# A change to a kernel

A Trainium2 kernel in raw Bass. Each change is traced through the code before it is run; then its result is given, and at the end why.

## The inputs

From the reference program:

~~~python
kernel_name = 'mk_gnn_ffn_d1_gnn_r16_8a17b1'
~~~

The reference program's inputs, by name, type and shape:

~~~text
x: float32 [6250, 256]
src: int32 [100000]
dst: int32 [100000]
L0_gnn_W_in: float32 [256, 256]
L0_gnn_b_in: float32 [256]
L0_gnn_Wl: float32 [4, 256, 256]
L0_gnn_bl: float32 [4, 256]
L0_gnn_Wg: float32 [4, 256, 256]
L0_gnn_bg: float32 [4, 256]
L0_gnn_gamma: float32 [4, 256]
L0_gnn_beta: float32 [4, 256]
L0_ffn_Wr: float32 [256, 8]
L0_ffn_br: float32 [8]
L0_ffn_W1: float32 [8, 256, 512]
L0_ffn_b1: float32 [8, 512]
L0_ffn_W2: float32 [8, 512, 256]
L0_ffn_b2: float32 [8, 256]
L0_ffn_gamma: float32 [256]
L0_ffn_beta: float32 [256]
~~~

## The kernel

This version passes the check below. Parts that the changes do not touch are left out, as marked.

~~~python
import concourse.bass as bass
from concourse import mybir
from contextlib import ExitStack
F32 = mybir.dt.float32
F16 = mybir.dt.float16
BF16 = mybir.dt.bfloat16
F8 = mybir.dt.float8e4
I32 = mybir.dt.int32
I16 = mybir.dt.int16
U32 = mybir.dt.uint32
U16 = mybir.dt.uint16
U8 = mybir.dt.uint8
# ... lines 13 to 15 left out
ds = bass.ds
P = 128
N = 6250
NE = 100000
D = 256
KC = D // P
T = -(-N // P)
# ... lines 23 to 38 left out
MG = 4
MLOOP = (T - 1) // (2 * MG)
XT = 2 * MG
PLANES = 3
# ... lines 43 to 48 stand in the diff
FC = FF // P
PADDST = (T + 1) * P - P // 2 + 8
EPS = 1e-5
# ... lines 52 to 56 left out
SUP = RING
GR = LOOP + 1
ZSCALE = 1024.0
# ... lines 60 to 66 stand in the diff
class Steps:
    def __init__(self, eng, sem):
        self.eng, self.sem, self.base, self.k = eng, sem, 0, 0
    def at(self, base):
        self.base, self.k = base, 0
    def done(self, ins):
        ins.then_inc(self.sem, 1)
        self.k += 1
    def wait(self):
        self.eng.wait_ge(self.sem, self.base + self.k)
    def hold(self):
        hold(self.eng, self.sem, self.base + self.k)
def build(nc, x, src, dst, W_in, b_in, Wl, bl, Wg, bg, gamma, beta, Wr, br, W1, b1, W2, b2, fgamma, fbeta, out):
    assert all(e * DIV >> 11 == e // LANES for e in range(P)) and 2 * PARTS <= 24 and 2 * PAIRS == T - 1
    assert RING * LOOP == T - 1 and 2 * MG * MLOOP == T - 1 and NB <= 2 * 512 and FIELDS <= 10
    A = nc.dram_tensor("adjacency", [T, P, T, P // 4], I32).ap()
    AG = nc.dram_tensor("adjacency_general", [FIELDS * PK, PLANES, P, T, P], BF16).ap()
    ctx = ExitStack()
    with ctx:
        def sb(name, shape, dt=F32):
            return ctx.enter_context(nc.sbuf_tensor(name, shape, dt))
        def sem(name):
            return ctx.enter_context(nc.semaphore(name))
        tab = sb("tab", [P, 2 * T, 2 * D], F16)
        tabf = tab[:, :, :].rearrange("p t f -> p (t f)").bitcast(F32)
        X = tabf[:, 0:T * D].rearrange("p (t f) -> p t f", f=D)
# ... lines 93 to 114 left out
        before = scratch(T)
# ... lines 116 to 137 left out
        region = sb("region", [P, RW])
        at[0] = 0
        def work(*shape):
            words = 1
            for k in shape:
                words *= k
            return part(region, words, RW)
        hot_s = work(SLOTS * WP // 2).bitcast(BF16).rearrange("p (j s) -> p j s", s=WP)
        hot_a = work(WIN * P // 2).bitcast(F16).rearrange("p (s j) -> p s j", j=WIN)
        at[0] = 0
        ghot_s = work(WIN * W // 2).bitcast(BF16).rearrange("p (j s) -> p j s", s=W)
        ghot_d = work(WIN * P // 2).bitcast(F16).rearrange("p (s j) -> p s j", j=WIN)
        gwords = work(W).bitcast(I32)
        gmasked = work(PLANES * W).bitcast(I32).rearrange("p (k s) -> p k s", s=W)
        LW = 2 * LAYERS * KC * D + 2 * D
        later = sb("later", [P, LW])
        Wx = later[:, 0:LAYERS * KC * D].bitcast(F16).rearrange("p (a l k f) -> p a l k f", a=2, l=LAYERS, k=KC)
        Wg_s = later[:, LAYERS * KC * D:2 * LAYERS * KC * D].rearrange("p (k f) -> p k f", f=D)
# ... lines 156 to 164 left out
        hot_b = part(later, WIN * P // 2, LW).bitcast(F16).rearrange("p (s j) -> p s j", j=WIN)
        hot_d = [hot_a, hot_b]
        at[0] = 0
        Abuf = work((RING + 1) * T * P // 4)
        A_s = Abuf.bitcast(F8).rearrange("p (a m s) -> p a m s", m=T, s=P)
# ... lines 170 to 176 stand in the diff
        at[0] -= (RING + 1) * D
        gT = region[:, at[0]:at[0] + RING * SUPW].rearrange("p (b n) -> p b n", n=SUPW)
        gx = Abuf[:, 0:2 * TOP * FC * SUPW].bitcast(F16).rearrange("p (b a f n) -> p b a f n", b=2, a=2, n=SUPW)
# ... lines 180 to 187 stand in the diff
        xnb = sb("xnb", [P, D])
        xnT = sb("xnT", [P, KC, P])
        iota = sb("iota", [P, P], F16)
# ... lines 191 to 197 stand in the diff
        one_b = sb("one_b", [P, 1], BF16)
        zero_b = sb("zero_b", [P, P], BF16)
        tile_base = sb("tile_base", [P, T])
# ... lines 201 to 204 left out
        Win_s = sb("Win_s", [P, KC, D])
# ... lines 206 to 229 left out
        bound = sb("bound", [P, LAYERS])
# ... lines 231 to 236 left out
        wbound = sb("wbound", [P, LAYERS])
# ... lines 238 to 246 left out
        drel = [sb(f"drel{b}", [P, WIN], F16) for b in range(2)]
# ... lines 248 to 255 left out
        Wr_s = sb("Wr_s", [P, KC, EX])
        br_s = sb("br_s", [1, EX])
        mcol = sb("mcol", [P, KC])
        ra = sb("ra", [1, 12, EX])
        rscal = sb("rscal", [1, 3, 4])
        topi = sb("topi", [1, EX], U32)
        topw = sb("topw", [P, TOP])
        b1_s = sb("b1_s", [P, TOP, FC])
# ... lines 264 to 270 stand in the diff
        edges_in = sem("edges_in")
        wts_in = sem("wts_in")
        x0_in = sem("x0_in")
        x_in = [sem(f"x_in{c}") for c in range(MLOOP)]
        const_set = sem("const_set")
        pool_step = sem("pool_step")
        dve_setup = sem("dve_setup")
# ... lines 278 to 285 left out
        words_ready = sem("words_ready")
        masks_ready = sem("masks_ready")
        staged = sem("staged")
# ... lines 289 to 295 left out
        g_words = sem("g_words")
        g_masked = sem("g_masked")
        g_staged = sem("g_staged")
# ... lines 299 to 310 left out
        xnT_done = sem("xnT_done")
        xnT_copied = sem("xnT_copied")
        in_mm = sem("in_mm")
        h0_ready = sem("h0_ready")
        h0_summed = sem("h0_summed")
        hi0_ready = sem("hi0_ready")
        tab_ready = sem("tab_ready")
        hsum_ready = sem("hsum_ready")
        dve_start = sem("dve_start")
        mean_done = sem("mean_done")
        mean_copied = sem("mean_copied")
        ctx_done = sem("ctx_done")
        a_in = [sem(f"a_in{a}") for a in range(RING + 1)]
        plane_in = sem("plane_in")
        plane_used = sem("plane_used")
        agg_done = sem("agg_done")
        lo_ready = sem("lo_ready")
# ... lines 328 to 335 stand in the diff
        wscale_set = sem("wscale_set")
        whi_done = sem("whi_done")
        wx_ready = sem("wx_ready")
# ... lines 339 to 396 left out
        OUT_PER = [16 * (LOOP + 1), 16 * LOOP, 16 * LOOP]
        def spans(f):
            return f * PK, min(PK, T - f * PK)
        def tiles(eng, step, n0):
            step(n0, 0, 0, RING)
            with eng.Fori(0, LOOP) as i:
                for a in range(RING):
                    step(n0 + (i * RING + a + 1), i * RING + a + 1, i, a)
        def rows(t):
# ... lines 406 to 411 stand in the diff
                    step(i * RING + u, i, u, P)
            step(T - 1, LOOP, 0, LAST)
        def columns_all(step):
            step(0, 0, 0)
            for i in range(MLOOP):
                for k in range(1, 2 * MG + 1):
                    step(i * (2 * MG) + k, k, i)
        def every_word(eng, step):
            with eng.Fori(0, T) as m:
                with eng.Fori(0, FIELDS) as g:
# ... lines 422 to 425 left out
        def layers(eng, one):
            one(0, 0, False)
            with eng.Fori(1, LAYERS - 1) as l:
                one(l, l * T, False)
            one(LAYERS - 1, (LAYERS - 1) * T, True)
        @block.sync
        def _(sp):
            full = (CH - 1) * P * P
            rest = (NE - full) // P
# ... lines 435 to 440 left out
            for raw, v in ((raw_dst, dst), (raw_src, src)):
                sp.dma_start(raw[:, 0:CH - 1, :], v[0:full].rearrange("(k r e) -> r k e", r=P, e=P)).then_inc(edges_in, 16)
                sp.dma_start(raw[0:rest, CH - 1, :],
                             v[full:full + rest * P].rearrange("(r e) -> r e", e=P)).then_inc(edges_in, 16)
                sp.dma_start(raw[rest:rest + 1, CH - 1, 0:NE - full - rest * P],
                             v[full + rest * P:NE].rearrange("(r e) -> r e", r=1)).then_inc(edges_in, 16)
# ... lines 447 to 450 left out
            for c in range(MLOOP):
                t, n = 1 + c * XT, XT if c < MLOOP - 1 else XT - 1
                sp.dma_start(X[:, t:t + n, :], x[t * P:(t + n) * P, :].rearrange("(t p) f -> p t f", p=P)).then_inc(x_in[c], 16)
            sp.dma_start(X[0:LAST, T - 1, :], x[(T - 1) * P:N, :]).then_inc(x_in[MLOOP - 1], 16)
# ... lines 455 to 460 left out
            def write(h, m0, width):
                sp.wait_ge(staged, m0 + width + 1)
                sp.dma_start(A[:, :, ds(m0, width), :].rearrange("t p m s -> p t (m s)"),
                             stage32[h][:, :, 0:width, :].rearrange("p t m s -> p t (m s)")).then_inc(a_written[h], 16)
            with sp.Fori(0, MLOOP) as i:
                for h in range(2):
                    write(h, i * (2 * MG) + h * MG, MG)
            write(0, T - 1, 1)
            sp.wait_ge(a_written[0], 16 * (MLOOP + 2))
            sp.wait_ge(a_written[1], 16 * (MLOOP + 1))
            def layer_weights():
                sp.dma_start(bg_s, bg.rearrange("(o l) f -> o l f", o=1).to_broadcast([P, LAYERS, D])).then_inc(wl_in, 16)
                sp.dma_start(Wl_s, Wl.rearrange("l (k p) f -> p l k f", p=P)).then_inc(wl_in, 16)
# ... lines 474 to 488 stand in the diff
                    for k in range(PLANES):
                        sp.dma_start(AG[ds(g * PK, PK), k, :, ds(m, 1), :].rearrange("t p m s -> p t (m s)"),
# ... lines 491 to 495 left out
                with sp.Fori(0, LAYERS) as l:
                    with sp.Fori(0, T) as t:
                        with sp.Fori(0, PLANES) as k:
                            hold(sp, plane_used, (l * T + t) * PLANES + k + 1)
                            sp.dma_start(AG_s[:, 0, :, :].rearrange("p m s -> p (m s)"),
                                         AG[ds(t, 1), ds(k, 1), :, :, :].rearrange("o q p m s -> (o q p) (m s)")
# ... lines 502 to 509 left out
            for a in range(TOP):
                e = sp.value_load(topi[0:1, a:a + 1], min_val=0, max_val=EX - 1)
                chosen.append(e)
                sp.dma_start(W1_s[:, a * KC:(a + 1) * KC, :],
                             W1[ds(e, 1), :, :].rearrange("o (k p) f -> p (o k) f", p=P)).then_inc(w1_in[a], 16)
                sp.dma_start(b1_s[:, a, :], b1[ds(e, 1), :].rearrange("o (p c) -> (o p) c", c=FC)).then_inc(w1_in[a], 16)
            for a, e in enumerate(chosen):
                sp.dma_start(b2_s[:, a, :], b2[ds(e, 1), :].to_broadcast([P, D])).then_inc(b2_in, 16)
            for a, e in enumerate(chosen):
                sp.dma_start(W2_s[:, a, :, :], W2[ds(e, 1), :, :].rearrange("o (p c) f -> p (o c) f", c=FC)).then_inc(w2_in, 16)
            def store(t, i, u, r):
                sp.wait_ge(out_ready, t + SUP + 1)
                sp.dma_start(out[ds(t * P, r), :], xb[0:r, u, :]).then_inc(out_out[u], 16)
# ... lines 523 to 526 left out
        def _(pool):
# ... lines 528 to 533 left out
            own.done(nc.gpsimd.memset(ident[:], 0.0))
# ... lines 535 to 537 left out
            nc.gpsimd.affine_select(out=ident[:], in_=ident[:], compare_op=ALU.not_equal, fill=1.0, base=0,
                                    pattern=[[-1, P]], channel_multiplier=1).then_inc(const_set, 1)
            nc.gpsimd.affine_select(out=valid[:, T - 1:T], in_=valid[:, T - 1:T], compare_op=ALU.is_ge, fill=0.0,
                                    base=LAST - 1, pattern=[[0, 1]], channel_multiplier=-1).then_inc(const_set, 1)
            nc.gpsimd.iota(iota[:], pattern=[[1, P]], base=0, channel_multiplier=0,
                           allow_small_or_imprecise_dtypes=True).then_inc(const_set, 1)
            nc.gpsimd.iota(iota_w[:], pattern=[[1, W]], base=0, channel_multiplier=0,
                           allow_small_or_imprecise_dtypes=True).then_inc(const_set, 1)
            nc.gpsimd.iota(tile_base[:], pattern=[[P, T]], base=0, channel_multiplier=0,
                           allow_small_or_imprecise_dtypes=True).then_inc(const_set, 1)
            nc.gpsimd.iota(group_base[:], pattern=[[W, FIELDS]], base=0, channel_multiplier=0,
                           allow_small_or_imprecise_dtypes=True).then_inc(const_set, 1)
            nc.gpsimd.memset(mean_w[:], 1.0 / N).then_inc(const_set, 1)
            nc.gpsimd.memset(ones[:], 1.0).then_inc(const_set, 1)
            nc.gpsimd.memset(ones_b[:], 1.0).then_inc(const_set, 1)
            nc.gpsimd.memset(one_b[:], 1.0).then_inc(const_set, 1)
            nc.gpsimd.memset(zero_b[:], 0.0).then_inc(const_set, 1)
# ... lines 555 to 561 stand in the diff
            tiles3(pool, again)
            def rsqrt(t):
                r = rows(t)
                hold(pool, fvar_ready, t + 1)
                nc.gpsimd.tensor_scalar(sd[0:r, :], mv[0:r, 1:2], EPS, 1.0, ALU.add, ALU.mult).then_inc(pool_ffn, 1)
                hold(pool, pool_ffn, t + 1)
# ... lines 568 to 571 left out
        def _(dve):
# ... lines 573 to 576 left out
            dve.sem_inc(u_ready, RING)
            dve.sem_inc(x1_ready, RING)
            dve.sem_inc(g_masked, 1)
# ... lines 580 to 587 stand in the diff
            own.done(v.reduce_max(block_max[:], rawf[:], AX))
            dve.wait_ge(const_set, CONSTS)
            for k in range(CH):
# ... lines 591 to 605 left out
            own.done(v.tensor_tensor(stepf[:], odd, even, ALU.subtract))
# ... lines 607 to 640 left out
            def relative(m):
                start = dve.value_load(starts[0:1, m:m + 1], min_val=0, max_val=COLS - WIN)
                v.tensor_scalar(drel[m % 2][:], dstf[:, ds(start, WIN)], tile_base[:, m:m + 1], None,
                                ALU.subtract).then_inc(drel_ready, 1)
# ... lines 645 to 651 left out
            def hots(m, k, i):
# ... lines 653 to 659 left out
                for at, j in enumerate(slots):
                    if m > 1:
                        dve.wait_ge(hot_used, freed(m, j))
                    v.tensor_scalar(hot_s[:, j, :], iota_w[:, 0:WP], src_col[:, ds(first_block[0] + j, 1)],
                                    src_w[:, ds(first_block[0] + j, 1)], ALU.is_equal, ALU.mult).then_inc(hot_ready, 1)
                    if m == 0 and at == 0:
                        hot_rows(0)
                    if at == 1:
                        dve.wait_ge(x_in[i] if k else x0_in, 32 if k and i == MLOOP - 1 else 16)
# ... lines 669 to 687 left out
            def mask(m, a):
                dve.wait_ge(words_ready, m + 2)
                dve.wait_ge(staged, m + 1)
# ... lines 691 to 711 left out
            dve.wait_ge(deg_done, MG + 1 + T + 1)
# ... lines 713 to 717 left out
            def general():
                def word(n, m, g):
# ... lines 720 to 728 left out
                    dve.wait_ge(g_words, n + 2)
                    dve.wait_ge(g_staged, n + 1)
# ... lines 731 to 762 left out
            def low(n, to, h, at, made):
                dve.wait_ge(made, n + 1)
                v.scalar_tensor_tensor(out=tab[:, to, D:2 * D], in0=h, scalar=c_write[:, ds(at, 1)],
                                       in1=tab[:, to, 0:D], op0=ALU.mult, op1=ALU.subtract).then_inc(tab_ready, 1)
# ... lines 767 to 774 left out
            dve.wait_ge(h0_summed, 1)
            own.done(v.tensor_copy(hsum[:], bank[5][:, D:2 * D]))
            own.wait()
            dve.wait_ge(tab_ready, T)
# ... lines 779 to 785 left out
            v.scalar_tensor_tensor(out=wbound[:], in0=wmax[:, LAYERS:], scalar=-1.0, in1=wmax[:, 0:LAYERS],
                                   op0=ALU.mult, op1=ALU.max).then_inc(wmax_set, 1)
            dve.wait_ge(wsum_done, 1)
            own.done(v.tensor_scalar(wbound[:], bank[6][:, 0:LAYERS], 1e-30, 1.0 / SPAN, ALU.max, ALU.mult))
            own.wait()
            v.reciprocal(wscale[:], wbound[:]).then_inc(wscale_set, 1)
# ... lines 792 to 800 left out
            dve.sem_inc(wx_ready, 1)
# ... lines 802 to 814 left out
            def normal(t):
                end_own.at(t * CE + 2)
                dve.wait_ge(std2_ready, t + 1)
                end_own.done(v.reciprocal(rstd_all[:, ds(t, 1)], sd2[:]))
                end_own.wait()
                end_own.done(v.tensor_scalar(Zg, H[:, t, :], mv_all[:, t, 0:1], rstd_all[:, ds(t, 1)],
                                             ALU.subtract, ALU.mult))
                end_own.wait()
                add_rows(t, Zg).then_inc(xsum, 1)
            def one(l, n0, last):
                here, there = ((l + 1) & 1) * T, (l & 1) * T
                first = isinstance(l, int) and l == 0
# ... lines 827 to 830 left out
                start_own.hold()
                def step(n, t, i, a):
                    tile_own.at(n * CT)
                    tile_own.done(v.tensor_tensor(hs, tab[:, here + t, 0:D], tab[:, here + t, D:2 * D], ALU.add))
                    dve.wait_ge(lo_ready, n + 1)
                    tile_own.done(v.tensor_tensor(acc_s, acc[a][:, 0:D], lo_f[:, a, :], ALU.add))
                    tile_own.wait()
                    tile_own.done(v.tensor_scalar(Q, acc_s, c_read[:, ds(t, 1)], None, ALU.mult))
                    tile_own.wait()
                    v.scalar_tensor_tensor(out=U[:, 0, :], in0=hs, scalar=c_own[:, ds(t, 1)], in1=Q, op0=ALU.mult,
                                           op1=ALU.add).then_inc(u_ready, 1)
# ... lines 842 to 849 stand in the diff
                                        apply_absolute_value=True).then_inc(scan_done, 1)
                    if late:
                        normal(t - 1)
                    dve.wait_ge(mm_done, n + 1)
                    tile_own.done(v.scalar_tensor_tensor(out=Z, in0=bank[4][:, 0:D], scalar=c_back[:, ds(n, 1)],
# ... lines 855 to 857 left out
                    tile_own.hold()
                    tile_own.done(v.bn_stats(st[:], Zn))
                    tile_own.hold()
# ... lines 861 to 864 left out
                    tile_own.done(v.tensor_scalar(Z, Zn, mv[:, 0:1], rs[:], ALU.subtract, ALU.mult))
# ... lines 866 to 871 left out
                    if not last:
# ... lines 873 to 877 left out
                    v.tensor_tensor(H[:, t, :], hf, xb[:, u, :], ALU.add).then_inc(x1_ready, 1)
# ... lines 879 to 882 left out
                if not last:
                    dve.wait_ge(tab_ready, (l + 2) * T)
                    dve.sem_inc(hsum_ready, 1)
                if first:
                    dve.wait_ge(scan_done, 2 * LOOP + 2)
# ... lines 888 to 936 left out
            def choose(a):
                e = dve.value_load(topi[0:1, a:a + 1], min_val=0, max_val=EX - 1)
                v.tensor_copy(e_sel[:, a, :].unsqueeze(2), e_tab[:, :, ds(e, 1)]).then_inc(sel_ready, 1)
            def xf_low(t):
                i, u, r = t // SUP, t % SUP, rows(t)
                dve.wait_ge(xfT_copied, t + 1)
                v.scalar_tensor_tensor(out=xfT[:, i % 2, 1, :, u * P:u * P + r], in0=T3[3 + u % 2][:, :, 0:r],
                                       scalar=ZSCALE, in1=xfT[:, i % 2, 0, :, u * P:u * P + r], op0=ALU.mult,
                                       op1=ALU.subtract).then_inc(xfT_split, 1)
# ... lines 946 to 961 left out
            def w1_low(a):
                for k in range(a * KC, (a + 1) * KC):
                    dve.wait_ge(w1_high, k + 1)
                    v.scalar_tensor_tensor(out=W1x[:, 1, k, :], in0=W1_s[:, k, :], scalar=e_sel[:, a, 0:1],
                                           in1=W1x[:, 0, k, :], op0=ALU.mult, op1=ALU.subtract).then_inc(w1_split, 1)
            def w2_low(a):
                dve.wait_ge(w2_high, a + 1)
                v.scalar_tensor_tensor(out=W2x[:, 1, a, :, :], in0=W2_s[:, a, :, :], scalar=e_sel[:, a, 1:2],
                                       in1=W2x[:, 0, a, :, :], op0=ALU.mult, op1=ALU.subtract).then_inc(w2_split, 1)
            def g_low(i, f):
                q, w = i * TOP * FC + f, in_group(i) * P if in_group(i) == SUP else LAST
                dve.wait_ge(g_high, q + 1)
                v.scalar_tensor_tensor(out=gx[:, i % 2, 1, f, 0:w], in0=gT[:, q % RING, 0:w],
                                       scalar=g_scale[:, f // FC:f // FC + 1], in1=gx[:, i % 2, 0, f, 0:w], op0=ALU.mult,
                                       op1=ALU.subtract).then_inc(g_split, 1)
# ... lines 977 to 1016 left out
            def b2_rows():
# ... lines 1018 to 1024 left out
                rest = b2c[few]
                for k in range(3):
                    own.done(v.tensor_copy(b2_part[few, k, :], rest))
                    own.wait()
                    if k < 2:
                        own.done(v.tensor_tensor(b2_rest[few, k, :], rest, b2_part[few, k, :], ALU.subtract))
                        own.wait()
                        rest = b2_rest[few, k, :]
# ... lines 1033 to 1074 left out
            for i in range(GR + 1):
                ffn(i)
        @block.scalar
# ... lines 1078 to 1086 stand in the diff
                    act.wait_ge(deg_done, m + 1)
                for f in sorted(range(PARTS), key=lambda f: f % 4):
                    n = min(LANES, P - f * LANES)
                    if f < 4:
                        hold(act, masks_ready, m * 4 + f + 1)
# ... lines 1092 to 1097 stand in the diff
                a.activation(X[:, t, :], bank[7][:, 0:D], ACT.Copy).then_inc(h0_ready, 1)
            def extract(m, k, i):
                act.wait_ge(xvar_ready, m + 1)
                a.activation(xsd[:], xmv[:, 1:2], ACT.Sqrt, bias=eps_c[:]).then_inc(xstd_ready, 1)
                if k:
                    act.wait_ge(xnT_done, m)
                    a.activation(xnT[:], T3[4], ACT.Copy).then_inc(xnT_copied, 1)
                    unpack(m - 1, k - 1, i)
                hold(act, xscale_ready, m + 1)
# ... lines 1107 to 1109 left out
                act.wait_ge(hot_used, (m + 1) * WIN)
                for half in range(2):
                    ins = a.activation(words[:, k % 2, half * HALFP:(half + 1) * HALFP],
# ... lines 1113 to 1121 stand in the diff
            def general():
                act.wait_ge(a_written[0], 16 * (MLOOP + 2))
                act.wait_ge(a_written[1], 16 * (MLOOP + 1))
                def word(n, m, g):
                    act.wait_ge(g_used, (n + 1) * COLS + WIN)
                    act.wait_ge(g_masked, n + 1)
                    for half in range(2):
                        ins = a.activation(gwords[:, half * HALF:(half + 1) * HALF], bank[half][:, 0:HALF], ACT.Copy)
                    ins.then_inc(g_words, 1)
# ... lines 1131 to 1133 left out
                    ins = a.activation(gstage, gmasked, ACT.Copy)
                    ins.then_inc(g_staged, 1)
# ... lines 1136 to 1142 left out
            def high(n, to, h, at, asked, done):
                act.wait_ge(asked, n + 1)
                a.activation(tab[:, to, 0:D], h, ACT.Copy, scale=c_write[:, ds(at, 1)]).then_inc(done, 1)
            act.wait_ge(a_written[0], 16 * (MLOOP + 2))
            act.wait_ge(a_written[1], 16 * (MLOOP + 1))
            act.wait_ge(scales_set, 1)
            with act.Fori(0, T // SEVEN) as i:
# ... lines 1150 to 1155 stand in the diff
            act.wait_ge(wx_ready, 1)
            def spread(t):
                act.wait_ge(var2_ready, t + 1)
# ... lines 1159 to 1174 stand in the diff
                    a.activation(sd[:], mv[:, 1:2], ACT.Sqrt, bias=eps_c[:]).then_inc(std_ready, 1)
                    if not last:
                        high(n, there + t, hf, n + T, h_ready, hi_ready)
                    if isinstance(l, int) and l == 0 and s == 0:
                        act.wait_ge(scan_done, i * 2 + 2)
                        for b, w in enumerate((W1, W2)):
                            a.dma_start(scan_s[b], w.rearrange("e a b -> (e a b)").rearrange("(c p f) -> c p f", p=P, f=SCAN)[
                                ds(i, 1), :, :].rearrange("o p f -> (o p) f")).then_inc(scan_in[b], 16)
                tiles(act, step, n0)
                if last:
                    spread(T - 1)
            layers(act, one)
            act.wait_ge(xmean_done, 1)
            a.activation(mcol[:], bank[5][:, 0:KC], ACT.Copy).then_inc(xmean_copied, 1)
# ... lines 1189 to 1194 left out
            def xf_high(t):
                i, u, r = t // SUP, t % SUP, rows(t)
                act.wait_ge(xfT_done, t + 1)
                a.activation(xfT[:, i % 2, 0, :, u * P:u * P + r], T3[3 + u % 2][:, :, 0:r], ACT.Copy,
# ... lines 1199 to 1212 left out
            def w1_high_part(e):
                act.wait_ge(sel_ready, e + 1)
                act.wait_ge(w1_in[e], 32)
                for k in range(e * KC, (e + 1) * KC):
                    a.activation(W1x[:, 0, k, :], W1_s[:, k, :], ACT.Copy, scale=e_sel[:, e, 0:1]).then_inc(w1_high, 1)
            def w2_high_part(e):
                act.wait_ge(w2_in, 16 * TOP)
                a.activation(W2x[:, 0, e, :, :], W2_s[:, e, :, :], ACT.Copy, scale=e_sel[:, e, 1:2]).then_inc(w2_high, 1)
# ... lines 1221 to 1253 left out
        def _(pe):
            mm = nc.tensor.matmul
            pe.sem_inc(g_used, WIN)
            pe.sem_inc(agg_done, RING)
            pe.sem_inc(g_deg, 1)
            pe.sem_inc(plane_used, 1)
            pe.sem_inc(deg_done, MG + 1)
            pe.wait_ge(const_set, CONSTS)
            for s in range(2):
# ... lines 1263 to 1266 left out
                if s == 0:
                    pe.wait_ge(before_set, 1)
                    mm(bank[4][0:1, 0:T], ones[:, 0:1], before[:], start=True, stop=True).then_inc(starts_sum, 1)
# ... lines 1270 to 1278 left out
            def counts(m, k, i):
                if k:
                    pe.wait_ge(words_ready, m)
# ... lines 1282 to 1297 left out
                if k:
                    degrees(m - 1, k - 1)
                    add_mean(m - 1, mean_w)
            def turn(t):
                pe.wait_ge(xn_ready, t + 1)
                for k in range(KC):
                    ins = nc.tensor.transpose(T3[4][:, k, :], xnb[:, k * P:(k + 1) * P], ident[:])
                ins.then_inc(xnT_done, 1)
            def product(t):
                pe.wait_ge(xnT_copied, t + 1)
                if isinstance(t, int) and t == 0:
                    pe.wait_ge(wts_in, WTS)
                mm(bank[7][:, 0:D], ones[0:1, :], bin_s[0:1, :], start=True, stop=False)
                for k in range(KC):
                    ins = mm(bank[7][:, 0:D], xnT[:, k, :], Win_s[:, k, :], start=False, stop=k == KC - 1)
                ins.then_inc(in_mm, 1)
            def add_mean(t, weights):
                pe.wait_ge(h0_ready, t + 1)
                return mm(bank[5][:, D:2 * D], weights[:], X[:, t, :], start=False,
                          stop=isinstance(t, int) and t == T - 1)
            for k in range(KC):
                mm(bank[5][:, D + k * P:D + (k + 1) * P], zero_b[:], zero_b[:], start=k == 0, stop=False)
            clear(True)
            columns_all(counts)
            turn(T - 1)
            pe.wait_ge(wsq_set, 1)
# ... lines 1324 to 1335 stand in the diff
                    def blocks(i, start, stop):
                        for j in range(WIN):
                            q = (n * (COLS // WIN) + i) * WIN + j
                            pe.wait_ge(g_hot, q + 1)
                            for half in range(2):
                                ins = mm(bank[half][:, 0:HALF], ghot_d[:, :, j], ghot_s[:, j, half * HALF:(half + 1) * HALF],
# ... lines 1342 to 1344 left out
                    with pe.Fori(1, COLS // WIN - 1) as i:
                        blocks(i, False, False)
                    blocks(COLS // WIN - 1, False, True)
                    hold(pe, g_staged, n + 2)
                    for k in range(PLANES):
                        for t in range(PK):
                            ins = mm(bank[6][:, ds(g * PK + t, 1)], gstage[:, k, t * P:(t + 1) * P], one_b[:],
# ... lines 1352 to 1354 left out
                every_word(pe, word)
                clear(False).then_inc(g_deg, 1)
            f = read_flag(pe)
# ... lines 1358 to 1373 stand in the diff
                ins.then_inc(mm_done, 1)
            def mean(l):
                pe.wait_ge(hsum_ready, l + 1)
                for k in range(KC):
# ... lines 1378 to 1386 stand in the diff
                    ins = mm(bank[5][:, D:2 * D], mean_s[:, k, :], Wg_s[:, l * KC + k, :], start=k == 0, stop=k == KC - 1)
                ins.then_inc(ctx_done, 1)
            def fast():
                def aggregate(l, n, a, i, last_l):
                    here = ((l + 1) & 1) * T
                    if a == RING and l:
                        pe.wait_ge(tab_ready, (l + 1) * T - 1)
                    pe.wait_ge(u_ready, n + 1)
                    hold(pe, a_in[a], (l + 1) * 16 if a == RING else (l * LOOP + i + 1) * 16)
                    for m in range(T):
                        if last_l is not None and m == BEFORE_T:
# ... lines 1398 to 1424 stand in the diff
                        for k in range(PLANES):
                            pe.wait_ge(plane_in, (n * PLANES + k + 1) * 16)
                            for m in range(T):
                                ins = mm(acc[a][:, :], AG_s[:, 0, m, :], tab[:, here + m, :],
# ... lines 1429 to 1431 left out
                        pe.sem_inc(agg_done, 1)
                        turn_u(n)
                        product_u(n, l)
                    tiles(pe, step, l * T)
# ... lines 1436 to 1442 left out
            mm(bank[6][:, 0:3 * EX], ones[:], e_lim[:], start=True, stop=True).then_inc(lim_sum, 1)
            pe.wait_ge(hsum_ready, LAYERS + 1)
            for k in range(KC):
                ins = mm(bank[5][:, k:k + 1], hsum[:, k * P:(k + 1) * P], mean_w[:, 0:1], start=True, stop=True)
# ... lines 1447 to 1451 left out
            def turn(t):
# ... lines 1453 to 1463 left out
            mm(bank[5][:, 0:TOP], ones[0:1, :], ra[:, 9, 0:TOP], start=True, stop=True).then_inc(w_spread, 1)
            SPLIT = ((0, 0), (0, 1), (1, 0))
            def up(i, f):
# ... lines 1467 to 1469 left out
                if i == 0 and f % FC == 0:
                    pe.wait_ge(w1_split, (f // FC + 1) * KC)
# ... lines 1472 to 1524 left out
~~~

## The check

Each version is built for the chip and then run in the instruction-level simulator with its race detector on. The run must end, and the outputs must be finite and agree with the reference within bounds. A version can fail by a data race, a semaphore race, a deadlock, NaN or inf, wrong values, a read of memory that it has not written, or a refusal by the build. The simulator fills memory that was never written with NaN and refuses most reads of bytes that still belong to an earlier tile.

## Change 1, to the kernel above

~~~diff
--- before.py
+++ after.py
@@ -43,6 +43,17 @@
 RING = 3
 LOOP = (T - 1) // RING
 LAYERS = 4
+LEAD = 3
+CATCH_UP = {3: {2: ("bound", 0), 5: ("context", 0), 38: ("turn", 0), 46: ("product", 0)},
+            4: {28: ("turn", 1), 36: ("product", 1)},
+            5: {18: ("turn", 2), 26: ("product", 2)},
+            6: {8: ("turn", 3), 16: ("product", 3), 46: ("turn", 4)},
+            7: {5: ("product", 4), 36: ("turn", 5), 44: ("product", 5)},
+            8: {26: ("turn", 6), 34: ("product", 6)},
+            9: {16: ("turn", 7), 24: ("product", 7)},
+            10: {6: ("turn", 8), 14: ("product", 8), 45: ("turn", 9)},
+            11: {4: ("product", 9), 35: ("turn", 10), 43: ("product", 10)},
+            12: {25: ("turn", 11), 33: ("product", 11)}}
 SEVEN = 7
 assert T % SEVEN == 0
 EX, FF, TOP = 8, 512, 2
@@ -60,7 +71,7 @@
 TINY = 1e-15
 SCAN = 512
 TURN_AT, PRODUCT_AT = 0, 8
-BEFORE_T, BEFORE_MM = 19, 28
+BEFORE_T, BEFORE_MM = 14, 24
 def hold(eng, sem, value):
     eng.wait_ge(sem, value)
     eng.nop(nofuse=True)
@@ -170,7 +181,6 @@
         A32_s = Abuf.bitcast(I32).rearrange("p (a w) -> p a w", a=RING + 1)
         AG_s = Abuf.bitcast(BF16).rearrange("p (a m s) -> p a m s", m=T, s=P)
         U = work(RING * D).rearrange("p (a f) -> p a f", f=D)
-        Ux = U[:, 1, :].bitcast(F16).rearrange("p (a f) -> p a f", f=D)
         uT = work(D).bitcast(F16).rearrange("p (a k n) -> p a k n", k=KC, n=P)
         at[0] += (RING + 1) * D
         Wl_s = region[:, at[0]:at[0] + LAYERS * KC * D].rearrange("p (l k f) -> p l k f", l=LAYERS, k=KC)
@@ -180,8 +190,8 @@
         assert RING * SUPW <= (RING + 4) * D
         lo_f = work((RING + 1) * D).rearrange("p (a f) -> p a f", f=D)
         acc_s, hs, Q, Z, Zn, Zg, hf = (work(D) for _ in range(7))
+        xb = work(RING * D).rearrange("p (a f) -> p a f", f=D)
         mean_s = work(D).rearrange("p (k n) -> p k n", k=KC)
-        xb = work(RING * D).rearrange("p (a f) -> p a f", f=D)
         bg_s = region[:, (RING + 1) * T * P // 4:(RING + 1) * T * P // 4 + LAYERS * D].rearrange("p (l f) -> p l f", f=D)
         assert at[0] <= RW and LAYERS * D == (RING + 1) * D
         Wsq = U[:, 0:KC, :]
@@ -191,7 +201,6 @@
         rep = sb("rep", [P, P, WIN], F16)
         iota_w = sb("iota_w", [P, W], I16)
         ident = sb("ident", [P, P])
-        ident_h = sb("ident_h", [P, P], F16)
         mean_w = sb("mean_w", [P, P])
         mean_last = sb("mean_last", [P, P])
         ones = sb("ones", [P, P])
@@ -264,7 +273,6 @@
         fgam = sb("fgam", [P, D])
         fbet = sb("fbet", [P, D])
         bank = [ctx.enter_context(nc.psum_tensor(f"bank{i}", [P, 512], F32)) for i in range(8)]
-        uT_bank = bank[3][:, 0:D].bitcast(F16).rearrange("p (a k n) -> p a k n", a=2, k=KC)
         T3 = [bank[i][:, 0:D].rearrange("p (k n) -> p k n", k=KC) for i in range(8)]
         acc = [bank[0], bank[1], bank[2], bank[7]]
         raw_set = sem("raw_set")
@@ -328,8 +336,7 @@
         u_ready = sem("u_ready")
         uT_done = sem("uT_done")
         uT_copied = sem("uT_copied")
-        u_high = sem("u_high")
-        u_split = sem("u_split")
+        uT_split = sem("uT_split")
         wl_in = sem("wl_in")
         wmax_set = sem("wmax_set")
         wsum_done = sem("wsum_done")
@@ -406,6 +413,8 @@
             return P if t < T - 1 else LAST
         def in_group(i):
             return min(SUP, T - i * SUP) if 0 <= i < GR else 0
+        def slot_of(n):
+            return (n - 1) % RING if n else RING
         def tiles3(eng, step):
             with eng.Fori(0, LOOP) as i:
                 for u in range(RING):
@@ -474,15 +483,21 @@
                 sp.dma_start(b1_all[:], b1.rearrange("e (p c) -> p e c", c=FC)).then_inc(b1_in, 16)
                 sp.dma_start(Wg_s, Wg.rearrange("l (k p) f -> p (l k) f", p=P)).then_inc(wl_in, 16)
             def fast():
+                def load(n, t, i, a):
+                    if not (isinstance(n, int) and n <= RING):
+                        sp.wait_ge(agg_done, n + 1)
+                    sp.dma_start(A32_s[:, a, :],
+                                 A[ds(t, 1), :, :, :].rearrange("o p m s -> (o p) (m s)")).then_inc(a_in[a], 16)
+                for n in range(LEAD):
+                    load(n, n, 0, slot_of(n))
                 layer_weights()
-                def one(l, n0, last):
-                    def load(n, t, i, a):
-                        sp.wait_ge(agg_done, n + 1)
-                        sp.dma_start(A32_s[:, a, :],
-                                     A[ds(t, 1), :, :, :].rearrange("o p m s -> (o p) (m s)")).then_inc(a_in[a], 16)
-                    tiles(sp, load, n0)
-                with sp.Fori(0, LAYERS) as l:
-                    one(l, l * T, False)
+                for n in range(LEAD, RING + 1):
+                    load(n, n, 0, slot_of(n))
+                with sp.Fori(1, LOOP) as i:
+                    for a in range(RING):
+                        load(i * RING + a + 1, i * RING + a + 1, i, a)
+                with sp.Fori(1, LAYERS) as l:
+                    tiles(sp, load, l * T)
             def general():
                 def planes(n, m, g):
                     sp.wait_ge(g_staged, n + 2)
@@ -555,7 +570,7 @@
             nc.gpsimd.memset(half_c[:], -0.5).then_inc(const_set, 1)
             nc.gpsimd.iota(rep[:], pattern=[[1, P], [0, WIN]], base=0, channel_multiplier=0,
                            allow_small_or_imprecise_dtypes=True).then_inc(const_set, 1)
-            pool.wait_ge(tab_ready, T)
+            pool.wait_ge(wx_ready, 1)
             def again(t, i, u, r):
                 hold(pool, x1_ready, t + 1)
                 nc.gpsimd.dma_start(xb[0:r, u, :], x[ds(t * P, r), :]).then_inc(x2_in[u], 16)
@@ -580,8 +595,6 @@
             dve.sem_inc(out_ready, SUP)
             own.done(v.memset(eps_c[:], EPS))
             own.done(v.memset(before[:], 0.0))
-            dve.wait_ge(const_set, 1)
-            own.done(v.tensor_copy(ident_h[:], ident[:]))
             dve.wait_ge(edges_in, 96)
             v.tensor_copy(rawf[:], raw_dst[:]).then_inc(raw_cast, 1)
             dve.wait_ge(raw_cast, 1)
@@ -842,8 +855,8 @@
                     late = last and a < RING
                     if late:
                         moments(t - 1)
-                    dve.wait_ge(u_high, n + 1)
-                    v.tensor_tensor(Ux[:, 1, :], U[:, 0, :], Ux[:, 0, :], ALU.subtract).then_inc(u_split, 1)
+                    dve.wait_ge(uT_copied, n + 2)
+                    v.tensor_tensor(uT[:, 1, :, :], T3[3], uT[:, 0, :, :], ALU.subtract).then_inc(uT_split, 1)
                     if first and a in (1, 2):
                         dve.wait_ge(scan_in[a - 1], i * 16 + 16)
                         v.tensor_reduce(w_lim[:, ds(i + (a - 1) * 2 * EX, 1)], scan_s[a - 1], AX, ALU.max,
@@ -1078,9 +1091,9 @@
         def _(act):
             a = nc.scalar
             act.sem_inc(scan_done, 2)
-            for s in (staged, words_ready, uT_copied, uT_done, g_words, g_staged):
+            for s in (staged, words_ready, uT_copied, uT_split, g_words, g_staged):
                 act.sem_inc(s, 1)
-            def unpack(m, k, i):
+            def unpack(m, k, i, between=None):
                 h, slot = k // MG % 2, k % MG
                 if slot == 0:
                     act.wait_ge(a_written[h], 16 * (i + k // (2 * MG) + 1))
@@ -1092,6 +1105,8 @@
                     counts = masked8[:, f % 4, 0:T * LANES, f // 4].rearrange("p (t s) -> p t s", s=LANES)
                     ins = a.activation(stage[h][:, :, slot, f * LANES:f * LANES + n], counts[:, :, 0:n], ACT.Copy,
                                        saturate=False)
+                    if between and f == 4:
+                        between()
                 ins.then_inc(staged, 1)
             def h0(t):
                 hold(act, in_mm, t + 1)
@@ -1113,9 +1128,10 @@
                                        bank[k % 2 * 2 + half][:, 0:HALFP], ACT.Copy)
                 ins.then_inc(words_ready, 1)
             columns_all(extract)
-            unpack(T - 1, 2 * MG, MLOOP - 1)
-            act.wait_ge(xnT_done, T)
-            a.activation(xnT[:], T3[4], ACT.Copy).then_inc(xnT_copied, 1)
+            def last_rows():
+                act.wait_ge(xnT_done, T)
+                a.activation(xnT[:], T3[4], ACT.Copy).then_inc(xnT_copied, 1)
+            unpack(T - 1, 2 * MG, MLOOP - 1, last_rows)
             h0(T - 1)
             act.wait_ge(sqrt_asked, 1)
             a.activation(nstd[:], nmax[:, 0:1], ACT.Sqrt).then_inc(sqrt_done, 1)
@@ -1150,6 +1166,10 @@
                 for k in range(SEVEN):
                     t = i * SEVEN + k
                     a.activation(tab[:, T + t, 0:D], X[:, t, :], ACT.Copy, scale=c_write[:, ds(t, 1)]).then_inc(hi0_ready, 1)
+            def mean_copy(l):
+                act.wait_ge(mean_done, l + 1)
+                a.activation(mean_s, T3[5], ACT.Copy).then_inc(mean_copied, 1)
+            mean_copy(0)
             act.wait_ge(wscale_set, 1)
             for l in range(LAYERS):
                 a.activation(Wx[:, 0, l, :, :], Wl_s[:, l, :, :], ACT.Copy, scale=wscale[:, l:l + 1]).then_inc(whi_done, 1)
@@ -1159,16 +1179,13 @@
                 a.activation(sd2[:], mv_all[:, t, 1:2], ACT.Sqrt, bias=eps_c[:]).then_inc(std2_ready, 1)
             def one(l, n0, last):
                 there = (l & 1) * T
-                act.wait_ge(mean_done, l + 1)
-                a.activation(mean_s, T3[5], ACT.Copy).then_inc(mean_copied, 1)
+                if not (isinstance(l, int) and l == 0):
+                    mean_copy(l)
                 def step(n, t, i, s):
                     act.wait_ge(agg_done, n + RING + 1)
                     a.activation(lo_f[:, s, :], acc[s][:, D:2 * D], ACT.Copy).then_inc(lo_ready, 1)
-                    act.wait_ge(u_ready, RING + n + 1)
                     act.wait_ge(uT_done, n + 1)
-                    a.activation(Ux[:, 0, :], U[:, 0, :], ACT.Copy).then_inc(u_high, 1)
-                    act.wait_ge(uT_done, n + 2)
-                    a.activation(uT, uT_bank, ACT.Copy).then_inc(uT_copied, 1)
+                    a.activation(uT[:, 0, :, :], T3[3], ACT.Copy).then_inc(uT_copied, 1)
                     if last and s < RING:
                         spread(t - 1)
                     act.wait_ge(var_ready, n + 1)
@@ -1324,12 +1341,12 @@
             for k in range(KC):
                 ins = mm(bank[2][:, 0:D], ones[:], Wsq[:, k, :], start=k == 0, stop=k == KC - 1)
             ins.then_inc(norms_done, 1)
+            product(T - 1)
             degrees(T - 1, 2 * MG)
-            product(T - 1)
-            add_mean(T - 1, mean_last).then_inc(h0_summed, 1)
             clear(False).then_inc(deg_done, 1)
             pe.wait_ge(bad_set, 1)
             mm(bank[4][:, 0:1], ones[:], bad[:], start=True, stop=True).then_inc(bad_sum, 1)
+            add_mean(T - 1, mean_last).then_inc(h0_summed, 1)
             def general():
                 def word(n, m, g):
                     pe.wait_ge(g_words, n + 1)
@@ -1358,16 +1375,15 @@
             with pe.If(f == 1):
                 general()
             def turn_u(n):
-                pe.wait_ge(u_split, n + 1)
-                pe.wait_ge(uT_copied, n + 1)
-                for b in range(2):
-                    for k in range(KC):
-                        ins = nc.tensor.transpose(uT_bank[:, b, k, :], Ux[:, b, k * P:(k + 1) * P], ident_h[:])
+                pe.wait_ge(u_ready, RING + n + 1)
+                pe.wait_ge(uT_split, n + 1)
+                for k in range(KC):
+                    ins = nc.tensor.transpose(T3[3][:, k, :], U[:, 0, k * P:(k + 1) * P], ident[:])
                 ins.then_inc(uT_done, 1)
             def product_u(n, l):
-                if l == 0:
+                if isinstance(n, int) and n == 0:
                     pe.wait_ge(wx_ready, 1)
-                pe.wait_ge(uT_copied, n + 2)
+                pe.wait_ge(uT_split, n + 2)
                 parts = [(a, b, k) for a, b in ((0, 0), (0, 1), (1, 0)) for k in range(KC)]
                 for q, (a, b, k) in enumerate(parts):
                     ins = mm(bank[4][:, 0:D], uT[:, a, k, :], Wx[:, b, l, k, :], start=q == 0, stop=q == len(parts) - 1)
@@ -1378,9 +1394,9 @@
                     ins = mm(T3[5][:, k, :], hsum[:, k * P:(k + 1) * P], mean_w[:] if l else ident[:], start=True,
                              stop=True)
                 ins.then_inc(mean_done, 1)
-                if l == 0:
-                    pe.wait_ge(wmax_set, 1)
-                    mm(bank[6][:, 0:LAYERS], ones[:], wbound[:], start=True, stop=True).then_inc(wsum_done, 1)
+            def weight_bound():
+                pe.wait_ge(wmax_set, 1)
+                mm(bank[6][:, 0:LAYERS], ones[:], wbound[:], start=True, stop=True).then_inc(wsum_done, 1)
             def context(l):
                 pe.wait_ge(mean_copied, l + 1)
                 for k in range(KC):
@@ -1398,27 +1414,63 @@
                             turn_u(n - 1)
                         if last_l is not None and m == BEFORE_MM:
                             product_u(n - 1, last_l)
-                        if a == RING and l == 0:
-                            pe.wait_ge(tab_ready, m + 1)
                         if a == RING and m == T - 1:
                             mean(l)
                         ins = mm(acc[a][:, :], A_s[:, a, m, :], tab[:, here + m, :], start=m == 0, stop=m == T - 1)
                     ins.then_inc(agg_done, 1)
                     if a == RING:
                         context(l)
-                def rest(l):
-                    with pe.Fori(0, LOOP) as i:
+                def rest(l, i0):
+                    with pe.Fori(i0, LOOP) as i:
                         for a in range(RING):
                             aggregate(l, l * T + i * RING + a + 1, a, i, l)
-                for l in range(LAYERS):
-                    aggregate(l, l * T, RING, 0, l - 1 if l else None)
-                    rest(l)
+                def lead():
+                    for c in range(T // SEVEN + LEAD - 1):
+                        for n in range(LEAD):
+                            if not 0 <= c - n < T // SEVEN:
+                                continue
+                            a = slot_of(n)
+                            if c == n:
+                                hold(pe, a_in[a], 16)
+                            for m in range((c - n) * SEVEN, (c - n + 1) * SEVEN):
+                                if n == 0:
+                                    pe.wait_ge(tab_ready, m + 1)
+                                ins = mm(acc[a][:, :], A_s[:, a, m, :], tab[:, T + m, :], start=m == 0, stop=m == T - 1)
+                            if c - n == T // SEVEN - 1:
+                                ins.then_inc(agg_done, 1)
+                    mean(0)
+                def catch_up(n):
+                    a = slot_of(n)
+                    if n > RING:
+                        pe.wait_ge(u_ready, n + 1)
+                    hold(pe, a_in[a], ((n - 1) // RING + 1) * 16)
+                    for m in range(T):
+                        what, k = CATCH_UP[n].get(m, (None, 0))
+                        if what == "bound":
+                            weight_bound()
+                        if what == "context":
+                            context(0)
+                        if what == "turn":
+                            turn_u(k)
+                        if what == "product":
+                            product_u(k, 0)
+                        ins = mm(acc[a][:, :], A_s[:, a, m, :], tab[:, T + m, :], start=m == 0, stop=m == T - 1)
+                    ins.then_inc(agg_done, 1)
+                lead()
+                for n in CATCH_UP:
+                    catch_up(n)
+                rest(0, max(CATCH_UP) // RING)
+                for l in range(1, LAYERS):
+                    aggregate(l, l * T, RING, 0, l - 1)
+                    rest(l, 0)
                 turn_u(LAYERS * T - 1)
                 product_u(LAYERS * T - 1, LAYERS - 1)
             def general():
                 def layer(l, here):
                     pe.wait_ge(tab_ready, (l + 1) * T)
                     mean(l)
+                    if l == 0:
+                        weight_bound()
                     context(l)
                     def step(n, t, i, a):
                         pe.wait_ge(u_ready, n + 1)
~~~

### Trace

1. Hunks in order.
- Constants: adds `LEAD`, `CATCH_UP`; `BEFORE_T, BEFORE_MM` become 14, 24.
- Region: drops `Ux`; swaps `xb` and `mean_s`.
- Drops `ident_h` and `uT_bank`. Semaphores `u_high`, `u_split` give way to `uT_split`. Adds `slot_of`.
- Sync: the first four adjacency loads lose their wait, and `layer_weights` sits after three of them.
- Pool: the `xb` loads are gated by `wx_ready`.
- DVE: the `ident_h` copy and its `const_set` wait go; the low half comes from `T3[3]` (bank 3).
- ACT: initial increment of `uT_split` instead of `uT_done`; `unpack` takes a callback; `mean_copy(0)` is earlier; the high half comes from bank 3.
- PE: `product(T-1)`, `add_mean(T-1)`, `turn_u`, `product_u` and `weight_bound` move or change; `lead` and `catch_up` are new.

2. Region layout, D=256, T=49. Abuf ends at A = 4·49·32 = 6272 words. U is A..A+3D, uT ..A+4D, lo_f A+4D..A+8D, seven tiles A+8D..A+15D. `xb` is now A+15D..A+18D and `mean_s` A+18D..A+19D; the total is unchanged. `Wl_s` covers A+8D..A+16D. The old `mean_s` lay in its last D words, and the new one is clear of it, which an early `mean_copy(0)` needs. Now `xb[:, 0]` overlaps `Wl_s`. Can Pool's DMA overwrite weights still being read? Pool waits `wx_ready`, raised by `dve.sem_inc(wx_ready, 1)` after the scaling. PE also relies on it to read finished `Wx`. DVE passed `dve.wait_ge(tab_ready, T)` before it, so the old gate is implied.

3. Unguarded loads. n=0,1,2,3 go to slots 3,0,1,2, all distinct. The old waits for n=0..2 were met by PE's initial `agg_done` of 3, so only n=3 loses a real wait. Could slot 2 (words 3136..4703) still hold the hot buffers? Their PE reads precede PE's `bad_sum`, and `fast()` is taken on a flag derived from it; slots 0, 1 and 3 rest on the same order. The flag-reading lines are left out. n=4 waits `agg_done` 5, so two groups (n=0 and 1) are complete and slot 0 is free.

4. Load counts. `catch_up(4)` holds `a_in[0]` at (3//3+1)·16 = 32, the second load of slot 0. `catch_up(12)` wants 64 on slot 2, from n=3,6,9,12. `rest(0, 4)` starts at n=13 with (4+1)·16 = 80. The second slot-0 DMA follows agg 1, which followed the first DMA, so no two loads share a semaphore in flight.

5. `lead`. T//SEVEN = 7, c runs 0..8. At c=0 only n=0 takes m=0..6. At c=4, n=0 takes 28..34, n=1 21..27, n=2 14..20. Do n=1 and n=2 read `tab` unguarded? n=0 has already waited `tab_ready` for larger m on the same engine. At c=8 n=2 takes 42..48. Completions come as n=0,1,2. Banks 7, 0, 1 differ, so the three open groups do not clear each other's bits; the Trainium skill's PSUM page limits clearing to one bank. Bank 7 was last read by `h0(T-1)`, covered by `add_mean`'s `h0_ready` wait; banks 0 and 1 were read by ACT before `hi0`, hence before `tab_ready`.

6. Start-up cycle. PE `mean(0)` needs `hsum_ready` 1; its initial increment falls in left-out lines. ACT `mean_copy(0)` then raises `mean_copied`. DVE reaches `wmax_set` after `wl_in`, and sync issues the weights without waiting on PE. PE enters `catch_up(3)`: its load is unconditional. At m=2 `weight_bound` gives `wsum_done`; DVE gives `wscale_set`; ACT scales and DVE raises `wx_ready`. At m=5 `context(0)` has `mean_copied`, and `Wg_s` is covered by the earlier `wmax_set` wait. At m=38 `turn_u(0)` needs DVE step 0, which needs context, agg 0 and `lo_ready`, all available. No cycle.

7. Catch-up waits. `catch_up(n)` waits `u_ready` n+1: DVE steps 0..n-3 have stored U, and step n-3 needs product n-4. n=4 needs product 0, in 3. n=7 needs step 4 and product 3, in 6. n=8 needs product 4, in 7. n=12 needs product 8, in 10. Turn 4, in 6 at m=46, needs product 3 (m=16) and agg 4. Turn 9, in 10, needs product 8 (m=14). Each turn k follows product k-1, through turn/product 11; n=13 then performs turn and product 12. The chain joins without a gap. For n=3 the `u_ready` wait is absent, but slot 2 and `lo_f[:, 2]` have no earlier user.

8. Transposed path. `turn_u(0)` needs `u_ready` 4 (3+1) and `uT_split` 1 from ACT. ACT waits `uT_done` 1, writes the high half, and `uT_copied` becomes 2. DVE waits for 2, reads bank 3 and the high half, and `uT_split` becomes 2; `product_u(0)` waits 2. For n=24 the values are 28, 25, 25, 26, 26; for n=195 they are 199, 196, 196, 197, 197. ACT and DVE read bank 3 in sequence, and PE's next write waits for DVE. Can ACT overwrite uT under product n? It waits for transpose n+1, issued after product n, and the Trainium skill's TensorE page has matmuls completing in program order. U[:, 0] is rewritten only after `uT_copied` n+2, which implies the transpose finished. Can another increment meet `uT_split` 1? DVE's first depends on `turn_u(0)`, so only ACT's can.

9. Operand legality. The transpose is fp32 into fp32 PSUM with fp32 `ident`, as `turn` does for `xnb`. DVE takes one PSUM and one SBUF input, shapes [P, 2, 128] alike, with an f16 output in SBUF. The rounding operates on the same U values, now transposed.

10. Column tail. `last_rows` runs after f=4 in order 0,4,8,... Is f=4 present? `PARTS` is left out, but the `f < 4` mask gating and `f // 4` byte index imply more than four parts. It waits `xnT_done` 49; `turn(T-1)` precedes PE's moved lines and needs no finished unpack of T-1. `product(T-1)` overwrites bank 7 after `add_mean(T-2)` saw `h0_ready`. `degrees(T-1)` then waits for staging that ACT can finish. `bad_sum` in bank 4 follows ACT's `xnT` copy, through product's wait. The moved `add_mean` still precedes `h0_summed`; whether `bad_set` needs that sum lies in left-out lines.

11. General path and later layers. `weight_bound` runs after `mean(0)` and before `context(0)`, so ACT and DVE are fed. `isinstance(n, int) and n == 0` holds for `tiles`' first step when l is the plain integer 0. Later layers do product 24 matmuls in, before `mean(l)` at m=48.

12. bg_s overlaps U and uT, but the first U write after its load is DVE's step 0, after its setup, and uT follows that. The removed DVE `const_set` wait guarded only `ident_h`; `own` counts relatively.

13. Weighing: no fault follows from the printed lines. The riskiest new access is Pool's load into `xb[:, 0]` over `Wl_s`, closed by `pool.wait_ge(wx_ready, 1)`; next is uT reuse, closed by `uT_split` and PE order. Residual risk sits in the left-out lines. The version is expected to pass.

Verdict before the run: it passes the check (chance of passing: 86 in 100).

### Result

The version passed the check. It also gave the right result on a Trainium2 chip.

## Why change 1 passed

A near version failed with a data race:

~~~text
RaceCondition: Single-core race (core 0)
WRITE(region) without proper synchronization with prior op READ(region) which is DVE instruction #1465, but this WRITE is only synchronized with DVE instructions through #1457.
Prior Instruction I-11758 : DVE TensorReduce out=[dt.float32@wmax_set+7:[[8, 128], [1, 1]]] in=[dt.float32@region_set+9856:[[11136, 128], [1, 512]]] op=AluOpType.min axis=AxisListType.X  update:S[dve_setup]++1
Current Instruction I-16108 : ACT Activation wait:S[mean_done]>=1 out=[dt.float32@region_set+10112:[[11136, 128], [1, 256]]] in=[dt.float32@bank5_set:[[512, 128], [1, 256]], 0, 1, 0] func=ActivationFunctionType.Copy  update:S[mean_copied]++1
~~~

From that version to this one (the hunks that bear on the fault; 16 others are left out):

~~~diff
--- before.py
+++ after.py
@@ -189,6 +191,6 @@
         lo_f = work((RING + 1) * D).rearrange("p (a f) -> p a f", f=D)
         acc_s, hs, Q, Z, Zn, Zg, hf = (work(D) for _ in range(7))
+        xb = work(RING * D).rearrange("p (a f) -> p a f", f=D)
         mean_s = work(D).rearrange("p (k n) -> p k n", k=KC)
-        xb = work(RING * D).rearrange("p (a f) -> p a f", f=D)
         bg_s = region[:, (RING + 1) * T * P // 4:(RING + 1) * T * P // 4 + LAYERS * D].rearrange("p (l f) -> p l f", f=D)
         assert at[0] <= RW and LAYERS * D == (RING + 1) * D
@@ -571,5 +571,5 @@
             nc.gpsimd.iota(rep[:], pattern=[[1, P], [0, WIN]], base=0, channel_multiplier=0,
                            allow_small_or_imprecise_dtypes=True).then_inc(const_set, 1)
-            pool.wait_ge(tab_ready, T)
+            pool.wait_ge(wx_ready, 1)
             def again(t, i, u, r):
                 hold(pool, x1_ready, t + 1)
~~~

The easiest place to break is the early `mean_copy(0)`, which ACT now issues before `act.wait_ge(wscale_set, 1)`. `Wl_s` occupies region words 8320 to 10367.

In the near version `mean_s` came before `xb`, at words 10112 to 10367, the last 256 words of layer 3's weights. The message names this pair: DVE's `TensorReduce` (min) reads 512 words from 9856, and ACT's Copy writes 256 words at 10112 with only `mean_done` >= 1 as its wait. That wait does not cover the reduce: ACT was synchronised with DVE through #1457, and the read is #1465.

Here `xb = work(RING * D)` precedes `mean_s`, so `mean_s` is 10880 to 11135, clear of the weights. `xb[:, 0]` now takes 10112 to 10367 instead, so Pool's gate moves from `tab_ready` to `pool.wait_ge(wx_ready, 1)`, which DVE raises once the weights have been used. The swap with the old gate was not run.

The kernel before the change had the old layout safely, because its mean copy stood after the four `Wx` scalings and ACT's `act.wait_ge(wx_ready, 1)`. The rule comes from the message and the code: a write by one engine over bytes still to be read by another engine needs a wait that covers the reader.

The trace in hindsight. The forecast was right. Step 2 decided it: it placed the old `mean_s` in the last D words of `Wl_s`, tied the new place to the early copy, and closed the resulting `xb` overlap with `wx_ready`.

Step 7 is false in "slot 2 and `lo_f[:, 2]` have no earlier user". `acc[2]` is `bank[2]`, which the `Wsq` product and the column counts wrote earlier, and step 3 itself put the hot buffers in slot 2.

Steps 2, 3, 6 and 10 leaned partly on left-out lines: the scaling before `wx_ready`, the flag read, the `wl_in` wait and `PARTS`. The pass settles for this build the doubts about the flag order and about `bad_set` against the moved `add_mean`.

To carry over. When a copy is moved ahead of a wait in a region with overlaid buffers, compute the word range of its destination and check that every reader of those bytes is ordered before it. If buffers are swapped to clear the overlap, repeat the check for the buffer that takes the old place.
